# Splitting the vector engine's long attention steps into half-width pieces, moving the variance clamp to the scalar engine, and reordering the denominator sums and running-max tiles

A Trainium2 kernel in raw Bass, reviewed for correctness before it was run.

## The reference

~~~python
import numpy as np
import jax
import jax.numpy as jnp
def _softmax(x, axis=-1):
    return jax.nn.softmax(x, axis=axis)
def _gelu(x):
    return jax.nn.gelu(x, approximate=True)
def _silu(x):
    return jax.nn.silu(x)
def _sigmoid(x):
    return jax.nn.sigmoid(x)
def _layernorm(x, axis=-1, eps=1e-05):
    m = jnp.mean(x, axis=axis, keepdims=True)
    v = jnp.var(x, axis=axis, keepdims=True)
    return (x - m) / jnp.sqrt(v + eps)
def _scatter_add(tgt, idx, src, axis=0):
    return tgt.at[idx].add(src)
def _segment_sum(src, seg, n):
    return jax.ops.segment_sum(src, seg, n)
kernel_name = 'mk_xattn_seq_d1_seqx_r2_7c8501'
def setup_inputs(seed: int=0):
    np.random.seed(seed)
    _w = jnp.asarray
    def _rec_inputs():
        import jax
        import jax.numpy as jnp
        _rk = jax.random.key(seed)
        x = -0.0002928 + 1 * jax.random.normal(jax.random.fold_in(_rk, 1), (8, 512, 1024), jnp.float32)
        _lenS = 512 - jax.random.randint(jax.random.fold_in(_rk, 7), (8,), 0, max(1, 512 // 4) + 1, jnp.int32)
        _lenS2 = 512 - jax.random.randint(jax.random.fold_in(_rk, 8), (8,), 0, max(1, 512 // 4) + 1, jnp.int32)
        _ctx_2048P = jax.random.normal(jax.random.fold_in(_rk, 12), (8, 16, 1024), jnp.float32)
        _ctx_2048c = jax.random.dirichlet(jax.random.fold_in(_rk, 512), 0.3 * jnp.ones((16,), jnp.float32), (8, 512))
        _ctx_2048t = jnp.einsum('bsk,bkd->bsd', _ctx_2048c, _ctx_2048P)
        _ctx_2048t = _ctx_2048t * jax.lax.rsqrt(jnp.mean(jnp.square(_ctx_2048t)) + 1e-12) * 0.953939
        ctx_2048 = -1.39393e-06 + 0.999914 * (_ctx_2048t + 0.3 * jax.random.normal(jax.random.fold_in(_rk, 612), (8, 512, 1024), jnp.float32))
        _validS = jnp.arange(512)[None, :] < _lenS[:, None]
        _validS2 = jnp.arange(512)[None, :] < _lenS2[:, None]
        _causal = jnp.tril(jnp.ones((512, 512), dtype=bool))
        mask_Bx1x2048_bf1 = jnp.ones((8, 1, 1024), dtype=bool)
        return (x, ctx_2048, mask_Bx1x2048_bf1)
    x, ctx_2048, mask_Bx1x2048_bf1 = _rec_inputs()
    def _L0_xattn_setup():
        import jax, jax.numpy as jnp
        import numpy as np
        import math
        N_HEADS = 16
        EPS = 1e-05
        def _masked_instance_norm(x, mask):
            m = mask.astype(x.dtype)
            x = x * m
            n_valid = jnp.sum(m, axis=-1, keepdims=True)
            mean = jnp.sum(x, axis=-1, keepdims=True) / n_valid
            var = jnp.sum(x * x, axis=-1, keepdims=True) / n_valid - mean * mean
            x = (x - mean) / jnp.sqrt(jax.nn.relu(var) + EPS)
            return x * m
        key = jax.random.key(seed)
        ks = jax.random.split(key, 8)
        bs, c, t1, t2 = (2, 512, 1024, 1024)
        s = 1.0 / math.sqrt(c)
        return {'x': jax.random.normal(ks[0], (bs, c, t1), jnp.float32), 'mask': jnp.ones((bs, 1, t1), jnp.bool_), 'kv': jax.random.normal(ks[1], (bs, c, t2), jnp.float32), 'kv_mask': jnp.ones((bs, 1, t2), jnp.bool_), 'Wq': jax.random.normal(ks[2], (c, c), jnp.float32) * s, 'bq': jnp.zeros((c,), jnp.float32), 'Wk': jax.random.normal(ks[3], (c, c), jnp.float32) * s, 'bk': jnp.zeros((c,), jnp.float32), 'Wv': jax.random.normal(ks[4], (c, c), jnp.float32) * s, 'bv': jnp.zeros((c,), jnp.float32)}
    _L0_xattn_all = _L0_xattn_setup()
    _L0_xattn_in = {k: v for k, v in _L0_xattn_all.items() if k in ('Wq', 'bq', 'Wk', 'bk', 'Wv', 'bv')}
    del _L0_xattn_all
    return {'x': x, 'ctx_2048': ctx_2048, 'mask_Bx1x2048_bf1': mask_Bx1x2048_bf1, 'L0_xattn_Wq': _L0_xattn_in['Wq'], 'L0_xattn_bq': _L0_xattn_in['bq'], 'L0_xattn_Wk': _L0_xattn_in['Wk'], 'L0_xattn_bk': _L0_xattn_in['bk'], 'L0_xattn_Wv': _L0_xattn_in['Wv'], 'L0_xattn_bv': _L0_xattn_in['bv']}
def reference(x, ctx_2048, mask_Bx1x2048_bf1, L0_xattn_Wq, L0_xattn_bq, L0_xattn_Wk, L0_xattn_bk, L0_xattn_Wv, L0_xattn_bv):
    import jax
    import jax.numpy as jnp
    def _L0_xattn_ref(x, mask, kv, kv_mask, Wq, bq, Wk, bk, Wv, bv):
        import jax, jax.numpy as jnp
        import numpy as np
        import math
        N_HEADS = 16
        EPS = 1e-05
        def _masked_instance_norm(x, mask):
            m = mask.astype(x.dtype)
            x = x * m
            n_valid = jnp.sum(m, axis=-1, keepdims=True)
            mean = jnp.sum(x, axis=-1, keepdims=True) / n_valid
            var = jnp.sum(x * x, axis=-1, keepdims=True) / n_valid - mean * mean
            x = (x - mean) / jnp.sqrt(jax.nn.relu(var) + EPS)
            return x * m
        bs, c, t1 = x.shape
        h = N_HEADS
        d = c // h
        scale = 1.0 / math.sqrt(d)
        q = jnp.einsum('oc,bct->bot', Wq, x) + bq[None, :, None]
        k = jnp.einsum('oc,bct->bot', Wk, kv) + bk[None, :, None]
        v = jnp.einsum('oc,bct->bot', Wv, kv) + bv[None, :, None]
        q = q.reshape(bs, h, d, t1).transpose(0, 1, 3, 2)
        k = k.reshape(bs, h, d, -1)
        v = v.reshape(bs, h, d, -1).transpose(0, 1, 3, 2)
        attn = jnp.einsum('bhqd,bhdk->bhqk', q * scale, k)
        attn = jnp.where(kv_mask[:, :, None, :], attn, -jnp.inf)
        attn = jax.nn.softmax(attn, axis=-1)
        mean = jnp.einsum('bhqk,bhkd->bhqd', attn, v)
        ex2 = jnp.einsum('bhqk,bhkd->bhqd', attn, v * v)
        std = jnp.sqrt(jax.nn.relu(ex2 - mean * mean))
        mean = mean.transpose(0, 1, 3, 2).reshape(bs, c, t1)
        std = std.transpose(0, 1, 3, 2).reshape(bs, c, t1)
        xn = _masked_instance_norm(x, mask)
        out = (xn * std + mean) * mask.astype(x.dtype)
        return out
    x = _L0_xattn_ref(x, mask_Bx1x2048_bf1, ctx_2048, mask_Bx1x2048_bf1, L0_xattn_Wq, L0_xattn_bq, L0_xattn_Wk, L0_xattn_bk, L0_xattn_Wv, L0_xattn_bv)
    return x
_drawn_inputs = setup_inputs
def setup_inputs(seed=0):
    import zlib
    import numpy as np
    out = dict(_drawn_inputs(seed))
    spreads = {'L0_xattn_bq': (0.0, 0.281), 'L0_xattn_bk': (0.0, 0.8), 'L0_xattn_bv': (0.0, 0.1)}
    factors = {}
    for name, (base, spread) in spreads.items():
        noise = np.random.default_rng([zlib.crc32(name.encode()), seed]).standard_normal(out[name].shape)
        drawn = base * np.exp(spread * noise) if base else spread * noise
        out[name] = jnp.asarray(drawn.astype(out[name].dtype))
    for name, factor in factors.items():
        out[name] = (out[name] * factor).astype(out[name].dtype)
    return out
~~~

## The kernel before

This version passed the check below.

Parts that the change does not touch are left out, as marked.

~~~python
from contextlib import ExitStack
import concourse.bass as bass
from concourse import mybir
F32 = mybir.dt.float32
F32R = mybir.dt.float32r
U8 = mybir.dt.uint8
ALU = mybir.AluOpType
ACT = mybir.ActivationFunctionType
AX_X = mybir.AxisListType.X
P = 128
EPS = 1e-5
MASKED = 2.0 ** 127
def wait(eng, sem, value):
    if isinstance(value, int) and value <= 0:
        return
    eng.wait_ge(sem, value)
def settled_wait(eng, sem, value):
    wait(eng, sem, value)
    if not isinstance(value, int):
        eng.nop(nofuse=True)
def project(nc, x, kv, mask, wqT, bq, wkT, bk, wvT, bv, scratch, norm_ab):
    B, C, T = x.shape
    CT = C // P
    TT = T // P
    HALF = 512
    NH = T // HALF
    HD = 32
    HEADS = C // HD
    BANKS = 8
    TILES = CT * NH
    TPB = 2 * TILES + TT
    assert TPB % BANKS == 0 and CT == 4 and NH == 2
    q_hi, q_lo, k_hi, k_lo, v_t, mask_f, mask_b = scratch
    with ExitStack() as ctx:
        def sb(name, shape, dt):
            return ctx.enter_context(nc.sbuf_tensor(name, shape, dt))
        def sem(name):
            return ctx.enter_context(nc.semaphore(name))
# ... lines 39 to 62 left out
        ps = [ctx.enter_context(nc.psum_tensor(f"proj{i}", [P, HALF], F32)) for i in range(BANKS)]
# ... lines 64 to 92 left out
        def _(sp):
# ... lines 94 to 104 left out
            def load_inputs(b, src, first):
                for r in range(CT):
                    if first == 0:
                        if isinstance(b, int) and b == 0:
                            sp.wait_ge(w_lo_done, 3 if r < 2 else 2)
                        else:
                            sp.wait_ge(lo_done, 8 * b - 3 + r)
# ... lines 112 to 156 left out
        def _(act):
# ... lines 158 to 161 left out
            def split(b, first):
                for r in range(CT):
                    wait(act, mm_done, TPB * b - TPB + TILES if first == 0 else TPB * b)
                    act.wait_ge(raw_in[r], 32 * b + (16 if first == 0 else 32))
                    act.activation(in_hi[:, first + r, :], raw[:, r, :], ACT.Copy).then_inc(hi_done, 1)
                    if first == 0:
# ... lines 168 to 196 left out
        def _(dve):
            for j in range(3):
                dve.wait_ge(w_hi_done, j + 1)
                half = raw[:, 2 * (j % 2):2 * (j % 2) + 2, :].rearrange("p s (c o) -> p (s c) o", o=C)
                dve.tensor_tensor(w_lo[:, j, :, :], half, w_hi[:, j, :, :].bitcast(F32),
                                  ALU.subtract).then_inc(w_lo_done, 1)
            def take_mask(b):
                settled_wait(dve, mask_in, 16 * b + 16)
# ... lines 205 to 208 left out
                dve.tensor_scalar(mask_row[:, :], mask_sb[0:1, :], MASKED, -MASKED, ALU.mult,
                                  ALU.add).then_inc(maskrow_done, 1)
                dve.tensor_reduce(nval[:, bass.ds(b, 1)], mask_sb[:, :], AX_X, ALU.add).then_inc(nval_done, 1)
            def split(b, first):
                if first == 0:
                    take_mask(b)
                for r in range(CT):
                    dve.wait_ge(hi_done, 8 * b + first + r + 1)
                    wait(dve, mm_done, TPB * b - TPB + TILES if first == 0 else TPB * b)
                    dve.tensor_tensor(in_lo[:, first + r, :], raw[:, r, :], in_hi[:, first + r, :].bitcast(F32),
                                      ALU.subtract).then_inc(lo_done, 1)
                    if first == 0:
                        settled_wait(dve, sq_done, 4 * b + r)
# ... lines 222 to 224 left out
                        dve.tensor_tensor_reduce(xm[:, :], raw[:, r, :], mask_sb[:, :], 1.0, 0.0, ALU.mult,
                                                 ALU.add, sum4[:, r:r + 1]).then_inc(xm_done, 1)
                if first == 0:
                    dve.wait_ge(xm_done, 4 * b + 4)
                    dve.tensor_copy(sums[:, bass.ds(b * CT, CT)], sum4[:, :]).then_inc(stat_done, 1)
                    settled_wait(dve, sq_done, 4 * b + 4)
                    dve.tensor_copy(sqs[:, bass.ds(b * CT, CT)], sq4[:, :]).then_inc(stat_done, 1)
            def evacuate_lo(b, n):
                for i in range(TILES):
# ... lines 234 to 239 left out
                    dve.scalar_tensor_tensor(out_lo[:, o % 2, cols], ps[t % BANKS][:, :], bqk[:, n, o:o + 1],
                                             out_hi[:, o % 2, cols].bitcast(F32), ALU.add,
                                             ALU.subtract).then_inc(evac_done, 1)
            def evacuate_v(b):
                for i in range(TT):
# ... lines 245 to 247 left out
                    dve.tensor_tensor(v_sb[:, :, i, :], ps[t % BANKS][:, :].rearrange("p (h d) -> p h d", d=HD),
                                      bv_sb[:, :].rearrange("p (h d) -> p h d", d=HD),
                                      ALU.add).then_inc(evac_done, 1)
            dve.wait_ge(consts_in, 48)
            split(0, 0)
# ... lines 253 to 267 left out
            def grouped(t):
                return t[:, :].rearrange("p (b c) -> p b c", c=CT)
            dve.tensor_tensor(grouped(mean), grouped(sums), by_batch, ALU.mult).then_inc(chain, 1)
            dve.tensor_tensor(grouped(var), grouped(sqs), by_batch, ALU.mult).then_inc(chain, 1)
            dve.wait_ge(chain, 3)
            dve.tensor_tensor(mean2[:, :], mean[:, :], mean[:, :], ALU.mult).then_inc(chain, 1)
            dve.wait_ge(chain, 4)
            dve.tensor_tensor(sqs[:, :], var[:, :], mean2[:, :], ALU.subtract).then_inc(root, 1)
            dve.wait_ge(root, 1)
            dve.tensor_scalar(var[:, :], sqs[:, :], 0.0, EPS, ALU.max, ALU.add).then_inc(chain, 1)
            dve.wait_ge(root, 2)
            dve.reciprocal(norm_ab[:, 0, :], mean2[:, :]).then_inc(chain, 1)
            dve.wait_ge(chain, 6)
            dve.scalar_tensor_tensor(norm_ab[:, 1, :], mean[:, :], -1.0, norm_ab[:, 0, :], ALU.mult,
                                     ALU.mult).then_inc(chain, 1)
            dve.wait_ge(chain, 7)
        @block.tensor
        def _(pe):
            pe.wait_ge(w_lo_done, 3)
            def products(b, t, pairs):
                wait(pe, evac_done, TPB * b + t - BANKS + 1)
                for n, (lhsT, rhs) in enumerate(pairs):
                    mm = pe.matmul(ps[t % BANKS][:, :], lhsT, rhs, start=(n == 0), stop=(n == len(pairs) - 1))
                mm.then_inc(mm_done, 1)
            def parts(a_hi, a_lo, b_hi, b_lo):
                return [(a_hi, b_hi), (a_hi, b_lo), (a_lo, b_hi)]
            def body(b, last=False):
                for n in range(2):
                    pe.wait_ge(lo_done, 8 * b + 4 + 4 * n)
                    for i in range(TILES):
                        out = slice((i // NH) * P, (i // NH + 1) * P)
                        cols = slice((i % NH) * HALF, (i % NH + 1) * HALF)
                        pairs = []
                        for c in range(CT):
                            pairs += parts(w_hi[:, n, c, out], w_lo[:, n, c, out],
                                           in_hi[:, 4 * n + c, cols], in_lo[:, 4 * n + c, cols])
                        products(b, TILES * n + i, pairs)
                for i in range(TT):
                    rows = slice(i * P, (i + 1) * P)
                    pairs = []
                    for c in range(CT):
                        pairs += parts(in_hi[:, 4 + c, rows], in_lo[:, 4 + c, rows],
                                       w_hi[:, 2, c, :], w_lo[:, 2, c, :])
                    products(b, 2 * TILES + i, pairs)
            over_batches(pe, body)
def attend(nc, x, out, ident_in, scratch, sum_rows, recip_rows, norm_ab):
    B, C, T = x.shape
    HD = 32
    GH = P // HD
    NG = B * C // P
    KT = T // P
    QH = 512
    SCALE = float(HD) ** -0.5
    MASK_ROW, MAX_ROW, ROWS = 3 * HD, 3 * HD + 1, 3 * HD + 3
    MACROS = 8
    assert GH == 4 and KT == 8 and T == 2 * QH
    q_hi, q_lo, k_hi, k_lo, v_t, mask_f, mask_b = scratch
    x_rows = x.rearrange("b c t -> (b c) t")
    out_rows = out.rearrange("b c t -> (b c) t")
    with ExitStack() as ctx:
        def sb(name, shape, dt):
            return ctx.enter_context(nc.sbuf_tensor(name, shape, dt))
        def psum(name, shape):
            return ctx.enter_context(nc.psum_tensor(name, shape, F32))
        def sem(name):
            return ctx.enter_context(nc.semaphore(name))
        q_sb = sb("q_sb", [P, GH, T], F32R)
        k_sb = sb("k_sb", [P, GH, T], F32R)
        v_sb = sb("v_sb_", [P, GH, KT * HD], F32)
        vv_sb = sb("vv_sb", [P, GH, KT, 2 * HD], F32)
        probs = sb("probs", [P, 4, KT, QH], F32)
        added = sb("added", [P, 2, GH, 2, QH], F32)
        pv_sb = sb("pv_sb", [P, 2, T], F32)
        mean_a = sb("mean_a", [P, T], F32)
# ... lines 342 to 345 left out
        sq_raw = sb("sq_raw", [P, T], F32)
        mean = sb("mean_", [P, T], F32)
        sq = sb("sq", [P, T], F32)
        std = sb("std", [P, T], F32)
        x_sb = sb("x_sb", [P, T], F32)
        recip = sb("recip", [P, T], F32)
        sum_sb = sb("sum_sb", [P, T], F32)
        sum_c = sb("sum_c", [P, GH, T // P], F32)
        recip_c = sb("recip_c", [P, GH, T // P], F32)
        recip_m = sb("recip_m", [P, GH, T // P], F32)
        mask_c = sb("mask_c", [P, T // P], F32)
        negmax2 = sb("negmax2", [P, 2, KT], F32)
        negmax = sb("negmax", [P, KT], F32)
        negmax_parts = sb("negmax_parts", [P, 2 * KT], F32)
        negmax_rows = sb("negmax_rows", [2 * KT, P], F32R)
        ab = sb("ab", [P, 2], F32)
        ones = sb("ones", [P, HD], F32)
        ident = sb("ident", [P, P], F32)
        score = psum("score", [P, 2, 2 * QH])
        qk_max = psum("qk_max", [P, T])
        pv = psum("pv", [P, 2, QH])
        consts = sem("consts")
        qk_in = [sem(f"qk_in{i}") for i in range(GH)]
        v_in = [sem(f"v_in{i}") for i in range(GH)]
        maxrow_in = [sem(f"maxrow_in{i}") for i in range(GH)]
        max_ready = sem("max_ready")
        max_taken = sem("max_taken")
        negmax_done = sem("negmax_done")
        parts_hi = sem("parts_hi")
        parts_done = sem("parts_done")
# ... lines 376 to 381 left out
        pv_taken = sem("pv_taken")
        first_added = sem("first_added")
        last_added = sem("last_added")
        all_added = sem("all_added")
        regrouped = [sem(f"regrouped{i}") for i in range(2)]
        sums_ready = sem("sums_ready")
        sums_taken = sem("sums_taken")
        sums_stored = sem("sums_stored")
        sums_in = sem("sums_in")
        recip_done = sem("recip_done")
# ... lines 392 to 396 left out
        meansq_done = sem("meansq_done")
        var_done = sem("var_done")
        relu_done = sem("relu_done")
        std_done = sem("std_done")
        x_in = sem("x_in")
        ab_done = sem("ab_done")
        xn_done = sem("xn_done")
        prod_done = sem("prod_done")
        out_done = sem("out_done")
        out_stored = sem("out_stored")
        block = ctx.enter_context(nc.Block())
        LAST = NG - 1
        def over_groups(eng, body):
            for g in range(3):
                body(g)
            with eng.Fori(3, LAST) as g:
                body(g)
            body(LAST)
        def is_last(g):
            return isinstance(g, int) and g == LAST
        def exists(f):
            return not isinstance(f, int) or f >= 0
        def has_head(g, j):
            return not (is_last(g) and j >= GH)
        @block.sync
        def _(sp):
            sp.dma_start(ident[:, :], ident_in).then_inc(consts, 16)
            def load_head(g, j):
# ... lines 425 to 427 left out
                for part, (q_src, k_src) in enumerate(((q_hi, k_hi), (q_hi, k_lo), (q_lo, k_hi))):
                    at = slice(part * HD, (part + 1) * HD)
                    sp.dma_start(q_sb[at, s, :].bitcast(F32), q_src[rows, :]).then_inc(qk_in[s], 16)
                    sp.dma_start(k_sb[at, s, :].bitcast(F32), k_src[rows, :]).then_inc(qk_in[s], 16)
                sp.dma_start(k_sb[MASK_ROW:MASK_ROW + 1, s, :].bitcast(F32),
                             mask_b[bass.ds(gg, 1), :]).then_inc(qk_in[s], 16)
                wait(sp, vsq_ready, 2 * (4 * g + j - GH + 1))
                sp.dma_start(v_sb[:, s, :], v_t[bass.ds(gg * P, P), s * KT * HD:(s + 1) * KT * HD]
                             ).then_inc(v_in[s], 16)
            def load_maxrow(g, j):
                s = j % GH
                sp.wait_ge(rows_done, 4 * g + j + 1)
                for n in range(2):
                    sp.dma_start(q_sb[MAX_ROW + n:MAX_ROW + n + 1, s, :].bitcast(F32).rearrange(
                                     "a (t q) -> a t q", q=P),
                                 negmax_rows[n * KT:(n + 1) * KT, :].bitcast(F32)).then_inc(maxrow_in[s], 16)
            def regroup(g, j):
                jj = j % GH
                settled_wait(sp, pv_taken, 2 * (4 * g + j + 1))
                if jj == 0:
                    wait(sp, folded, 2 * (g + j // GH))
                for n, dst in enumerate((mean_a, sq_a, mean_b, sq_b)):
                    sp.dma_start(dst[jj * HD:(jj + 1) * HD, :], pv_sb[n * HD:(n + 1) * HD, j % 2, :]
                                 ).then_inc(regrouped[j % 2], 16)
            def sums_to_queries(f):
                sp.wait_ge(sums_taken, f + 1)
                sp.dma_start(sum_rows[bass.ds(f * GH, GH), :], sum_sb[0:P:HD, :]).then_inc(sums_stored, 16)
                sp.wait_ge(sums_stored, 16 * (f + 1))
                wait(sp, recipm_done, f)
                sp.dma_start(sum_c[:, :, :], sum_rows[bass.ds(f * GH, GH), :].rearrange(
                    "h (p e) -> p h e", p=P)).then_inc(sums_in, 16)
                sp.dma_start(mask_c[:, :], mask_f[bass.ds(f, 1), :].rearrange(
                    "a (p e) -> p (a e)", p=P)).then_inc(sums_in, 16)
            def recip_to_channels(f):
                sp.wait_ge(recipm_done, f + 1)
# ... lines 463 to 465 left out
                wait(sp, scaled, 2 * f)
                for h in range(GH):
                    sp.dma_start(recip[h * HD:(h + 1) * HD, :],
                                 recip_rows[bass.ds(f * GH + h, 1), :].broadcast_to([HD, T])
                                 ).then_inc(recip_in, 16)
            def load_x(f):
                wait(sp, out_stored, 16 * f)
                sp.dma_start(x_sb[:, :], x_rows[bass.ds(f * P, P), :]).then_inc(x_in, 16)
            def store_out(f):
                sp.wait_ge(out_done, f + 1)
                sp.dma_start(out_rows[bass.ds(f * P, P), :], x_sb[:, :]).then_inc(out_stored, 16)
            sp.wait_ge(consts, 16 + 3)
            for j in range(3):
                load_head(0, j)
            load_maxrow(0, 0)
            def body(g):
                for j in range(GH):
                    if has_head(g, j + 1):
                        load_maxrow(g, j + 1)
                    if has_head(g, j + 3):
                        load_head(g, j + 3)
                    if j or exists(g - 1):
                        regroup(g if j else g - 1, j - 1 if j else GH - 1)
                    if j == 0 and exists(g - 1):
                        sums_to_queries(g - 1)
                    if j == 1 and exists(g - 1):
                        recip_to_channels(g - 1)
                    if j == 1 and exists(g - 2):
                        store_out(g - 2)
                    if j == 2 and exists(g - 1):
                        load_x(g - 1)
            over_groups(sp, body)
            regroup(LAST, GH - 1)
            sums_to_queries(LAST)
            recip_to_channels(LAST)
            store_out(LAST - 1)
            load_x(LAST)
            store_out(LAST)
            sp.wait_ge(out_stored, 16 * NG)
        @block.tensor
        def _(pe):
            pe.wait_ge(consts, 16 + 3)
            def max_tile(g, j, n, half):
                s = j % GH
                if n == 0 and half == 0:
                    pe.wait_ge(qk_in[s], 7 * 16 * (g + j // GH + 1))
                wait(pe, max_taken, 2 * KT * (4 * g + j) + 2 * n + half - 1)
                cols = slice(half * QH, (half + 1) * QH)
                pe.matmul(qk_max[:, cols], q_sb[0:MAX_ROW, s, n * P:(n + 1) * P],
                          k_sb[0:MAX_ROW, s, cols], start=True, stop=True).then_inc(max_ready, 1)
            def turn(g, j):
                pe.wait_ge(parts_done, 4 * g + j + 1)
                wait(pe, pv_taken, 2 * (4 * g + j - 1))
                pe.transpose(pv[0:2 * KT, 1, 0:P], negmax_parts[:, :], ident[:, :]).then_inc(turned, 1)
            def scores(g, j, m):
                if m == 0:
                    pe.wait_ge(maxrow_in[j], 32 * (g + 1))
                wait(pe, probs_ready, MACROS * (4 * g + j) + m - 1)
                for n in range(2):
                    kt = 2 * (m % 4) + n
                    mm = pe.matmul(score[:, m % 2, n * QH:(n + 1) * QH], k_sb[0:ROWS, j, kt * P:(kt + 1) * P],
                                   q_sb[0:ROWS, j, (m // 4) * QH:(m // 4 + 1) * QH], start=True, stop=True)
                mm.then_inc(score_ready, 1)
            def products(g, j, m):
                head, half = 4 * g + j, m // 4
                pe.wait_ge(probs_ready, MACROS * head + m + 1)
                if m == 0:
                    pe.wait_ge(vsq_ready, 2 * (head + 1))
                if m % 4 == 0:
                    wait(pe, pv_taken, 2 * head + half - 1)
                if m == 4 and has_head(g, j + 1):
                    pe.wait_ge(rows_done, head + 2)
                for n in range(2):
                    kt = 2 * (m % 4) + n
                    mm = pe.matmul(pv[64 * n:64 * n + 64, half, :], vv_sb[:, j, kt, :],
                                   probs[:, (2 * j + half) % 4, kt, :], start=(m % 4 == 0), stop=(m % 4 == 3))
                mm.then_inc(pv_done, 1)
            def sums(f):
                pe.wait_ge(all_added, 8 * f + 8)
                for half in range(2):
                    for part in range(2):
                        for h in range(GH):
                            mm = pe.matmul(qk_max[h * HD:(h + 1) * HD, half * QH:(half + 1) * QH], ones[:, :],
                                           added[:, half, h, part, :], start=(part == 0), stop=(part == 1))
                mm.then_inc(sums_ready, 1)
            for n in range(KT):
                for half in range(2):
                    max_tile(0, 0, n, half)
            turn(0, 0)
            for n in range(KT):
                for half in range(2):
                    max_tile(0, 1, n, half)
            def body(g):
                for j in range(GH):
                    for m in range(MACROS):
                        scores(g, j, m)
                        if m:
                            products(g, j, m - 1)
                        elif j:
                            products(g, j - 1, MACROS - 1)
                        elif exists(g - 1):
                            products(g - 1, GH - 1, MACROS - 1)
                        if m == 2 and has_head(g, j + 1):
                            turn(g, j + 1)
                        if j == 0 and m == 4 and exists(g - 1):
                            pe.wait_ge(max_taken, 2 * KT * (4 * g + 2) + 2 * m)
                            sums(g - 1)
                            pe.wait_ge(sums_taken, g)
                        if has_head(g, j + 2):
                            for half in range(2):
                                max_tile(g, j + 2, m, half)
            over_groups(pe, body)
            products(LAST, GH - 1, MACROS - 1)
            sums(LAST)
        @block.scalar
        def _(act):
            def square_v(g, j):
                s = j % GH
                act.wait_ge(v_in[s], 16 * (g + j // GH + 1))
                wait(act, pv_done, MACROS * (4 * g + j - GH + 1))
                v = v_sb[:, s, :].rearrange("p (k d) -> p k d", d=HD)
                act.activation(vv_sb[:, s, :, 0:HD], v, ACT.Copy).then_inc(vsq_ready, 1)
                act.activation(vv_sb[:, s, :, HD:2 * HD], v, ACT.Square).then_inc(vsq_ready, 1)
            def exp(g, j, m):
                head, half = 4 * g + j, m // 4
                unit = 2 * head + half
                act.wait_ge(score_ready, MACROS * head + m + 1)
                if m % 4 == 0:
                    wait(act, all_added, unit - 3)
                kt = 2 * (m % 4)
                act.activation(probs[:, (2 * j + half) % 4, kt:kt + 2, :].rearrange("p k q -> p (k q)"),
                               score[:, m % 2, :], ACT.Exp, scale=SCALE).then_inc(probs_ready, 1)
            def take_pv(g, j, half):
                head = 4 * g + j
                act.wait_ge(pv_done, MACROS * head + 4 * half + 4)
                if half == 0:
                    wait(act, regrouped[j % 2], 64 * (2 * g + j // 2))
                act.activation(pv_sb[:, j % 2, half * QH:(half + 1) * QH], pv[:, half, :],
                               ACT.Copy).then_inc(pv_taken, 1)
            def mean_squared(f):
                act.wait_ge(scaled, 2 * f + 2)
                wait(act, prod_done, f)
                act.activation(std[:, :], mean[:, :], ACT.Square).then_inc(meansq_done, 1)
            def normalise(f):
                act.wait_ge(x_in, 16 * (f + 1))
                act.wait_ge(ab_done, 2 * (f + 1))
                act.activation(x_sb[:, :], x_sb[:, :], ACT.Identity, bias=ab[:, 1:2],
                               scale=ab[:, 0:1]).then_inc(xn_done, 1)
            def root(f):
                act.wait_ge(relu_done, f + 1)
                act.activation(std[:, :], sq[:, :], ACT.Sqrt).then_inc(std_done, 1)
            square_v(0, 0)
            def body(g):
                for j in range(GH):
                    for m in range(MACROS):
                        exp(g, j, m)
                        if m == 1 and j:
                            take_pv(g, j - 1, 1)
                        if m == 1 and not j and exists(g - 1):
                            take_pv(g - 1, GH - 1, 1)
                        if m == 5:
                            take_pv(g, j, 0)
                        if m == 6 and has_head(g, j + 1):
                            square_v(g, j + 1)
                        if j == 0 and m == 4 and exists(g - 2):
                            root(g - 2)
                        if j == 3 and m == 2 and exists(g - 1):
                            mean_squared(g - 1)
                        if j == 3 and m == 4 and exists(g - 1):
                            normalise(g - 1)
            over_groups(act, body)
            take_pv(LAST, GH - 1, 1)
            root(LAST - 1)
            mean_squared(LAST)
            normalise(LAST)
            root(LAST)
        @block.vector
        def _(dve):
            dve.memset(q_sb[MASK_ROW:ROWS, :, :].bitcast(F32), 1.0).then_inc(consts, 1)
            dve.memset(k_sb[MASK_ROW:ROWS, :, :].bitcast(F32), 1.0).then_inc(consts, 1)
            dve.memset(ones[:, :], 1.0).then_inc(consts, 1)
            def take_max(g, j, n):
                head = 4 * g + j
                for half in range(2):
                    dve.wait_ge(max_ready, 2 * KT * head + 2 * n + half + 1)
                    if n == 0 and half == 0:
                        wait(dve, negmax_done, head)
                    dve.tensor_reduce(negmax2[:, half, n:n + 1], qk_max[:, half * QH:(half + 1) * QH], AX_X,
                                      ALU.max, negate=True).then_inc(max_taken, 1)
            def split_max(g, j):
                head = 4 * g + j
                settled_wait(dve, max_taken, 2 * KT * (head + 1))
                wait(dve, parts_done, head)
                dve.tensor_tensor(negmax[:, :], negmax2[:, 0, :], negmax2[:, 1, :],
                                  ALU.min).then_inc(negmax_done, 1)
                dve.wait_ge(negmax_done, head + 1)
                wait(dve, turned, head)
                dve.tensor_copy(negmax_parts[:, 0:KT].bitcast(F32R), negmax[:, :]).then_inc(parts_hi, 1)
                dve.wait_ge(parts_hi, head + 1)
                dve.tensor_tensor(negmax_parts[:, KT:2 * KT].bitcast(F32R), negmax[:, :], negmax_parts[:, 0:KT],
                                  ALU.subtract).then_inc(parts_done, 1)
            def take_rows(g, j):
                head = 4 * g + j
                dve.wait_ge(turned, head + 1)
                if j:
                    dve.wait_ge(maxrow_in[j - 1], 32 * (g + 1))
                dve.tensor_copy(negmax_rows[:, :], pv[0:2 * KT, 1, 0:P]).then_inc(rows_done, 1)
            def add_first(g, j, half):
                unit = 8 * g + 2 * j + half
                dve.wait_ge(pv_done, 4 * unit + 2)
                exps = probs[:, (2 * j + half) % 4, :, :].rearrange("p k q -> p (k q)")
                dve.tensor_tensor(exps[:, 0:2 * QH], exps[:, 0:2 * QH], exps[:, 2 * QH:4 * QH],
                                  ALU.add).then_inc(first_added, 1)
            def take_sums(f):
                dve.wait_ge(sums_ready, f + 1)
                wait(dve, sums_stored, 16 * f)
                dve.tensor_copy(sum_sb[:, :], qk_max[:, :]).then_inc(sums_taken, 1)
            def invert(f):
                settled_wait(dve, sums_in, 32 * (f + 1))
                wait(dve, recipm_done, f)
                dve.reciprocal(recip_c[:, :, :], sum_c[:, :, :]).then_inc(recip_done, 1)
                settled_wait(dve, recip_done, f + 1)
                wait(dve, recip_stored, 16 * f)
                dve.tensor_tensor(recip_m[:, :, :], recip_c[:, :, :],
                                  mask_c[:, :].rearrange("p (a e) -> p a e", a=1).broadcast_to([P, GH, T // P]),
                                  ALU.mult).then_inc(recipm_done, 1)
            def take_ab(f):
                wait(dve, xn_done, f)
                for n in range(2):
                    dve.tensor_copy(ab[:, n:n + 1], norm_ab[:, n, bass.ds(f, 1)]).then_inc(ab_done, 1)
            def variance(f):
                dve.wait_ge(meansq_done, f + 1)
                dve.tensor_tensor(sq[:, :], sq[:, :], std[:, :], ALU.subtract).then_inc(var_done, 1)
            def relu(f):
                dve.wait_ge(var_done, f + 1)
                dve.tensor_scalar(sq[:, :], sq[:, :], 0.0, None, ALU.max).then_inc(relu_done, 1)
            def times_std(f):
                dve.wait_ge(std_done, f + 1)
                dve.wait_ge(xn_done, f + 1)
                dve.tensor_tensor(x_sb[:, :], x_sb[:, :], std[:, :], ALU.mult).then_inc(prod_done, 1)
            def plus_mean(f):
                dve.wait_ge(prod_done, f + 1)
                dve.tensor_tensor(x_sb[:, :], x_sb[:, :], mean[:, :], ALU.add).then_inc(out_done, 1)
            for n in range(KT):
                take_max(0, 0, n)
            split_max(0, 0)
            take_rows(0, 0)
            for n in range(KT):
                take_max(0, 1, n)
            def body(g):
                for j in range(GH):
                    if has_head(g, j + 1):
                        split_max(g, j + 1)
                    for m in range(MACROS):
                        if has_head(g, j + 2):
                            take_max(g, j + 2, m)
                        if m == 1 and has_head(g, j + 1):
                            take_rows(g, j + 1)
                        if j == 0 and m == 3 and exists(g - 1):
                            take_sums(g - 1)
                        if m == 3:
                            add_first(g, j, 0)
                        if m == 7:
                            add_first(g, j, 1)
                        if j == 0 and m == 5 and exists(g - 2):
                            times_std(g - 2)
                        if j == 1 and m == 1 and exists(g - 2):
                            plus_mean(g - 2)
                        if j == 1 and m == 5 and exists(g - 1):
                            invert(g - 1)
                            take_ab(g - 1)
                        if j == 3 and m == 4 and exists(g - 1):
                            variance(g - 1)
                        if j == 3 and m == 5 and exists(g - 1):
                            relu(g - 1)
            over_groups(dve, body)
            times_std(LAST - 1)
            plus_mean(LAST - 1)
            take_sums(LAST)
            invert(LAST)
            take_ab(LAST)
            variance(LAST)
            relu(LAST)
            times_std(LAST)
            plus_mean(LAST)
        @block.gpsimd
        def _(pool):
            def add_last(g, j, half):
                unit = 8 * g + 2 * j + half
                pool.wait_ge(pv_done, 4 * unit + 4)
                exps = probs[:, (2 * j + half) % 4, :, :].rearrange("p k q -> p (k q)")
                pool.tensor_tensor(exps[:, 4 * QH:6 * QH], exps[:, 4 * QH:6 * QH], exps[:, 6 * QH:8 * QH],
                                   ALU.add).then_inc(last_added, 1)
                pool.wait_ge(last_added, unit + 1)
                pool.wait_ge(first_added, unit + 1)
                if j == 0:
                    wait(pool, sums_ready, g)
                pool.tensor_tensor(added[:, half, j, :, :].rearrange("p k q -> p (k q)"), exps[:, 0:2 * QH],
                                   exps[:, 4 * QH:6 * QH], ALU.add).then_inc(all_added, 1)
            def fold(f):
                for s in regrouped:
                    pool.wait_ge(s, 128 * (f + 1))
                wait(pool, scaled, 2 * f)
                pool.tensor_tensor(mean_raw[:, :], mean_a[:, :], mean_b[:, :], ALU.add).then_inc(folded, 1)
                pool.tensor_tensor(sq_raw[:, :], sq_a[:, :], sq_b[:, :], ALU.add).then_inc(folded, 1)
            def divide(f):
                pool.wait_ge(recip_in, 64 * (f + 1))
                pool.wait_ge(folded, 2 * (f + 1))
                wait(pool, out_done, f)
                pool.tensor_tensor(mean[:, :], mean_raw[:, :], recip[:, :], ALU.mult).then_inc(scaled, 1)
                pool.tensor_tensor(sq[:, :], sq_raw[:, :], recip[:, :], ALU.mult).then_inc(scaled, 1)
            def body(g):
                for j in range(GH):
                    if j:
                        add_last(g, j - 1, 1)
                    elif exists(g - 1):
                        add_last(g - 1, GH - 1, 1)
                    add_last(g, j, 0)
                    if j == 0 and exists(g - 1):
                        fold(g - 1)
                    if j == 2 and exists(g - 1):
                        divide(g - 1)
            over_groups(pool, body)
            add_last(LAST, GH - 1, 1)
            fold(LAST)
            divide(LAST)
def cross_attention(nc, x, kv, mask, wqT, bq, wkT, bk, wvT, bv, ident_in, out):
    B, C, T = x.shape
    groups = B * C // P
    def dram(name, shape):
        return nc.dram_tensor(name, shape, F32, kind="Internal").ap()
# ... lines 797 to 800 left out
    with nc.sbuf_tensor("norm_ab", [P, 2, groups], F32) as norm_ab:
        project(nc, x, kv, mask, wqT, bq, wkT, bk, wvT, bv, scratch, norm_ab)
        attend(nc, x, out, ident_in, scratch, sum_rows, recip_rows, norm_ab)
def kernel(x, ctx_2048, mask_Bx1x2048_bf1, L0_xattn_Wq, L0_xattn_bq, L0_xattn_Wk, L0_xattn_bk, L0_xattn_Wv,
# ... lines 805 to 821 left out
    args = [nc.dram_tensor(n, a.shape, mybir.dt.from_np(a.dtype), kind="ExternalInput").ap()
            for n, a in arrays.items()]
    out = nc.dram_tensor("out", arrays["x"].shape, F32, kind="ExternalOutput").ap()
# ... lines 825 to 827 left out
~~~

## The change

The change breaks the vector engine's long operations into 512-column pieces and spreads them over neighbouring macro steps, so that running-max reductions are not held behind them. The softmax denominators are produced and taken one PSUM bank at a time, so each bank returns to the max tiles as soon as it is free. The max tile of the first half is issued ahead of the value products, and the variance clamp moves to ScalarE as a Relu. Semaphore targets are rescaled where one increment becomes two.

~~~diff
--- before.py
+++ after.py
@@ -449,9 +449,9 @@
                 for n, dst in enumerate((mean_a, sq_a, mean_b, sq_b)):
                     sp.dma_start(dst[jj * HD:(jj + 1) * HD, :], pv_sb[n * HD:(n + 1) * HD, j % 2, :]
                                  ).then_inc(regrouped[j % 2], 16)
             def sums_to_queries(f):
-                sp.wait_ge(sums_taken, f + 1)
+                sp.wait_ge(sums_taken, 2 * f + 2)
                 sp.dma_start(sum_rows[bass.ds(f * GH, GH), :], sum_sb[0:P:HD, :]).then_inc(sums_stored, 16)
                 sp.wait_ge(sums_stored, 16 * (f + 1))
                 wait(sp, recipm_done, f)
                 sp.dma_start(sum_c[:, :, :], sum_rows[bass.ds(f * GH, GH), :].rearrange(
@@ -471,9 +471,9 @@
             def load_x(f):
                 wait(sp, out_stored, 16 * f)
                 sp.dma_start(x_sb[:, :], x_rows[bass.ds(f * P, P), :]).then_inc(x_in, 16)
             def store_out(f):
-                sp.wait_ge(out_done, f + 1)
+                sp.wait_ge(out_done, 2 * f + 2)
                 sp.dma_start(out_rows[bass.ds(f * P, P), :], x_sb[:, :]).then_inc(out_stored, 16)
             sp.wait_ge(consts, 16 + 3)
             for j in range(3):
                 load_head(0, j)
@@ -539,16 +539,17 @@
                     kt = 2 * (m % 4) + n
                     mm = pe.matmul(pv[64 * n:64 * n + 64, half, :], vv_sb[:, j, kt, :],
                                    probs[:, (2 * j + half) % 4, kt, :], start=(m % 4 == 0), stop=(m % 4 == 3))
                 mm.then_inc(pv_done, 1)
-            def sums(f):
+            def sums(f, maxima):
                 pe.wait_ge(all_added, 8 * f + 8)
                 for half in range(2):
+                    pe.wait_ge(max_taken, maxima - 1 + half)
                     for part in range(2):
                         for h in range(GH):
                             mm = pe.matmul(qk_max[h * HD:(h + 1) * HD, half * QH:(half + 1) * QH], ones[:, :],
                                            added[:, half, h, part, :], start=(part == 0), stop=(part == 1))
-                mm.then_inc(sums_ready, 1)
+                    mm.then_inc(sums_ready, 1)
             for n in range(KT):
                 for half in range(2):
                     max_tile(0, 0, n, half)
             turn(0, 0)
@@ -558,26 +559,29 @@
             def body(g):
                 for j in range(GH):
                     for m in range(MACROS):
                         scores(g, j, m)
+                        with_sums = j == 0 and m == 4 and exists(g - 1)
+                        if with_sums:
+                            sums(g - 1, 2 * KT * (4 * g + 2) + 2 * m)
+                            pe.wait_ge(sums_taken, 2 * g - 1)
+                        if has_head(g, j + 2):
+                            max_tile(g, j + 2, m, 0)
                         if m:
                             products(g, j, m - 1)
                         elif j:
                             products(g, j - 1, MACROS - 1)
                         elif exists(g - 1):
                             products(g - 1, GH - 1, MACROS - 1)
                         if m == 2 and has_head(g, j + 1):
                             turn(g, j + 1)
-                        if j == 0 and m == 4 and exists(g - 1):
-                            pe.wait_ge(max_taken, 2 * KT * (4 * g + 2) + 2 * m)
-                            sums(g - 1)
-                            pe.wait_ge(sums_taken, g)
+                        if with_sums:
+                            pe.wait_ge(sums_taken, 2 * g)
                         if has_head(g, j + 2):
-                            for half in range(2):
-                                max_tile(g, j + 2, m, half)
+                            max_tile(g, j + 2, m, 1)
             over_groups(pe, body)
             products(LAST, GH - 1, MACROS - 1)
-            sums(LAST)
+            sums(LAST, 2 * KT * (4 * LAST + 4))
         @block.scalar
         def _(act):
             def square_v(g, j):
                 s = j % GH
@@ -603,15 +607,18 @@
                 act.activation(pv_sb[:, j % 2, half * QH:(half + 1) * QH], pv[:, half, :],
                                ACT.Copy).then_inc(pv_taken, 1)
             def mean_squared(f):
                 act.wait_ge(scaled, 2 * f + 2)
-                wait(act, prod_done, f)
+                wait(act, prod_done, 2 * f)
                 act.activation(std[:, :], mean[:, :], ACT.Square).then_inc(meansq_done, 1)
             def normalise(f):
                 act.wait_ge(x_in, 16 * (f + 1))
                 act.wait_ge(ab_done, 2 * (f + 1))
                 act.activation(x_sb[:, :], x_sb[:, :], ACT.Identity, bias=ab[:, 1:2],
                                scale=ab[:, 0:1]).then_inc(xn_done, 1)
+            def relu(f):
+                act.wait_ge(var_done, 2 * (f + 1))
+                act.activation(sq[:, :], sq[:, :], ACT.Relu).then_inc(relu_done, 1)
             def root(f):
                 act.wait_ge(relu_done, f + 1)
                 act.activation(std[:, :], sq[:, :], ACT.Sqrt).then_inc(std_done, 1)
             square_v(0, 0)
@@ -632,27 +639,30 @@
                         if j == 3 and m == 2 and exists(g - 1):
                             mean_squared(g - 1)
                         if j == 3 and m == 4 and exists(g - 1):
                             normalise(g - 1)
+                        if j == 0 and m == 1 and exists(g - 2):
+                            relu(g - 2)
             over_groups(act, body)
             take_pv(LAST, GH - 1, 1)
+            relu(LAST - 1)
             root(LAST - 1)
             mean_squared(LAST)
             normalise(LAST)
+            relu(LAST)
             root(LAST)
         @block.vector
         def _(dve):
             dve.memset(q_sb[MASK_ROW:ROWS, :, :].bitcast(F32), 1.0).then_inc(consts, 1)
             dve.memset(k_sb[MASK_ROW:ROWS, :, :].bitcast(F32), 1.0).then_inc(consts, 1)
             dve.memset(ones[:, :], 1.0).then_inc(consts, 1)
-            def take_max(g, j, n):
+            def take_max(g, j, n, half):
                 head = 4 * g + j
-                for half in range(2):
-                    dve.wait_ge(max_ready, 2 * KT * head + 2 * n + half + 1)
-                    if n == 0 and half == 0:
-                        wait(dve, negmax_done, head)
-                    dve.tensor_reduce(negmax2[:, half, n:n + 1], qk_max[:, half * QH:(half + 1) * QH], AX_X,
-                                      ALU.max, negate=True).then_inc(max_taken, 1)
+                dve.wait_ge(max_ready, 2 * KT * head + 2 * n + half + 1)
+                if n == 0 and half == 0:
+                    wait(dve, negmax_done, head)
+                dve.tensor_reduce(negmax2[:, half, n:n + 1], qk_max[:, half * QH:(half + 1) * QH], AX_X,
+                                  ALU.max, negate=True).then_inc(max_taken, 1)
             def split_max(g, j):
                 head = 4 * g + j
                 settled_wait(dve, max_taken, 2 * KT * (head + 1))
                 wait(dve, parts_done, head)
@@ -669,18 +679,19 @@
                 dve.wait_ge(turned, head + 1)
                 if j:
                     dve.wait_ge(maxrow_in[j - 1], 32 * (g + 1))
                 dve.tensor_copy(negmax_rows[:, :], pv[0:2 * KT, 1, 0:P]).then_inc(rows_done, 1)
-            def add_first(g, j, half):
+            def add_first(g, j, half, n):
                 unit = 8 * g + 2 * j + half
                 dve.wait_ge(pv_done, 4 * unit + 2)
-                exps = probs[:, (2 * j + half) % 4, :, :].rearrange("p k q -> p (k q)")
-                dve.tensor_tensor(exps[:, 0:2 * QH], exps[:, 0:2 * QH], exps[:, 2 * QH:4 * QH],
-                                  ALU.add).then_inc(first_added, 1)
+                exps = probs[:, (2 * j + half) % 4, :, :]
+                dve.tensor_tensor(exps[:, n, :], exps[:, n, :], exps[:, 2 + n, :], ALU.add).then_inc(first_added, 1)
             def take_sums(f):
-                dve.wait_ge(sums_ready, f + 1)
-                wait(dve, sums_stored, 16 * f)
-                dve.tensor_copy(sum_sb[:, :], qk_max[:, :]).then_inc(sums_taken, 1)
+                for half in range(2):
+                    cols = slice(half * QH, (half + 1) * QH)
+                    dve.wait_ge(sums_ready, 2 * f + half + 1)
+                    wait(dve, sums_stored, 16 * f)
+                    dve.tensor_copy(sum_sb[:, cols], qk_max[:, cols]).then_inc(sums_taken, 1)
             def invert(f):
                 settled_wait(dve, sums_in, 32 * (f + 1))
                 wait(dve, recipm_done, f)
                 dve.reciprocal(recip_c[:, :, :], sum_c[:, :, :]).then_inc(recip_done, 1)
@@ -692,63 +703,70 @@
             def take_ab(f):
                 wait(dve, xn_done, f)
                 for n in range(2):
                     dve.tensor_copy(ab[:, n:n + 1], norm_ab[:, n, bass.ds(f, 1)]).then_inc(ab_done, 1)
-            def variance(f):
+            def variance(f, half):
+                cols = slice(half * QH, (half + 1) * QH)
                 dve.wait_ge(meansq_done, f + 1)
-                dve.tensor_tensor(sq[:, :], sq[:, :], std[:, :], ALU.subtract).then_inc(var_done, 1)
-            def relu(f):
-                dve.wait_ge(var_done, f + 1)
-                dve.tensor_scalar(sq[:, :], sq[:, :], 0.0, None, ALU.max).then_inc(relu_done, 1)
-            def times_std(f):
+                dve.tensor_tensor(sq[:, cols], sq[:, cols], std[:, cols], ALU.subtract).then_inc(var_done, 1)
+            def times_std(f, half):
+                cols = slice(half * QH, (half + 1) * QH)
                 dve.wait_ge(std_done, f + 1)
                 dve.wait_ge(xn_done, f + 1)
-                dve.tensor_tensor(x_sb[:, :], x_sb[:, :], std[:, :], ALU.mult).then_inc(prod_done, 1)
-            def plus_mean(f):
-                dve.wait_ge(prod_done, f + 1)
-                dve.tensor_tensor(x_sb[:, :], x_sb[:, :], mean[:, :], ALU.add).then_inc(out_done, 1)
+                dve.tensor_tensor(x_sb[:, cols], x_sb[:, cols], std[:, cols], ALU.mult).then_inc(prod_done, 1)
+            def plus_mean(f, half):
+                cols = slice(half * QH, (half + 1) * QH)
+                dve.wait_ge(prod_done, 2 * f + half + 1)
+                dve.tensor_tensor(x_sb[:, cols], x_sb[:, cols], mean[:, cols], ALU.add).then_inc(out_done, 1)
             for n in range(KT):
-                take_max(0, 0, n)
+                for half in range(2):
+                    take_max(0, 0, n, half)
             split_max(0, 0)
             take_rows(0, 0)
             for n in range(KT):
-                take_max(0, 1, n)
+                for half in range(2):
+                    take_max(0, 1, n, half)
             def body(g):
                 for j in range(GH):
                     if has_head(g, j + 1):
                         split_max(g, j + 1)
                     for m in range(MACROS):
+                        if j == 0 and m == 4 and exists(g - 1):
+                            take_sums(g - 1)
                         if has_head(g, j + 2):
-                            take_max(g, j + 2, m)
-                        if m == 1 and has_head(g, j + 1):
+                            take_max(g, j + 2, m, 0)
+                            take_max(g, j + 2, m, 1)
+                        if m == 2 and has_head(g, j + 1):
                             take_rows(g, j + 1)
-                        if j == 0 and m == 3 and exists(g - 1):
-                            take_sums(g - 1)
-                        if m == 3:
-                            add_first(g, j, 0)
+                        if m == 3 or m == 4:
+                            add_first(g, j, 0, m - 3)
                         if m == 7:
-                            add_first(g, j, 1)
-                        if j == 0 and m == 5 and exists(g - 2):
-                            times_std(g - 2)
-                        if j == 1 and m == 1 and exists(g - 2):
-                            plus_mean(g - 2)
+                            add_first(g, j, 1, 0)
+                        if m == 0 and (j or exists(g - 1)):
+                            add_first(g if j else g - 1, (j - 1) % GH, 1, 1)
+                        if j == 0 and m in (5, 6) and exists(g - 2):
+                            times_std(g - 2, m - 5)
+                        if j == 1 and m in (1, 2) and exists(g - 2):
+                            plus_mean(g - 2, m - 1)
                         if j == 1 and m == 5 and exists(g - 1):
                             invert(g - 1)
                             take_ab(g - 1)
-                        if j == 3 and m == 4 and exists(g - 1):
-                            variance(g - 1)
-                        if j == 3 and m == 5 and exists(g - 1):
-                            relu(g - 1)
+                        if j == 3 and m in (5, 6) and exists(g - 1):
+                            variance(g - 1, m - 5)
             over_groups(dve, body)
-            times_std(LAST - 1)
-            plus_mean(LAST - 1)
+            add_first(LAST, GH - 1, 1, 1)
+            for half in range(2):
+                times_std(LAST - 1, half)
+            for half in range(2):
+                plus_mean(LAST - 1, half)
             take_sums(LAST)
             invert(LAST)
             take_ab(LAST)
-            variance(LAST)
-            relu(LAST)
-            times_std(LAST)
-            plus_mean(LAST)
+            for half in range(2):
+                variance(LAST, half)
+            for half in range(2):
+                times_std(LAST, half)
+                plus_mean(LAST, half)
         @block.gpsimd
         def _(pool):
             def add_last(g, j, half):
                 unit = 8 * g + 2 * j + half
@@ -756,11 +774,11 @@
                 exps = probs[:, (2 * j + half) % 4, :, :].rearrange("p k q -> p (k q)")
                 pool.tensor_tensor(exps[:, 4 * QH:6 * QH], exps[:, 4 * QH:6 * QH], exps[:, 6 * QH:8 * QH],
                                    ALU.add).then_inc(last_added, 1)
                 pool.wait_ge(last_added, unit + 1)
-                pool.wait_ge(first_added, unit + 1)
+                pool.wait_ge(first_added, 2 * unit + 2)
                 if j == 0:
-                    wait(pool, sums_ready, g)
+                    wait(pool, sums_ready, 2 * g)
                 pool.tensor_tensor(added[:, half, j, :, :].rearrange("p k q -> p (k q)"), exps[:, 0:2 * QH],
                                    exps[:, 4 * QH:6 * QH], ALU.add).then_inc(all_added, 1)
             def fold(f):
                 for s in regrouped:
@@ -770,9 +788,9 @@
                 pool.tensor_tensor(sq_raw[:, :], sq_a[:, :], sq_b[:, :], ALU.add).then_inc(folded, 1)
             def divide(f):
                 pool.wait_ge(recip_in, 64 * (f + 1))
                 pool.wait_ge(folded, 2 * (f + 1))
-                wait(pool, out_done, f)
+                wait(pool, out_done, 2 * f)
                 pool.tensor_tensor(mean[:, :], mean_raw[:, :], recip[:, :], ALU.mult).then_inc(scaled, 1)
                 pool.tensor_tensor(sq[:, :], sq_raw[:, :], recip[:, :], ALU.mult).then_inc(scaled, 1)
             def body(g):
                 for j in range(GH):
~~~

## The check

The check is the build for the chip, then a run in the instruction-level simulator with its race detector on. The run must end, and the outputs must be finite and agree with the reference within bounds. The ways it can end:

A. it passes
B. a data race: two accesses to the same memory (SBUF, PSUM or DRAM) that nothing orders, a PSUM bank conflict among them
C. a semaphore race: a wait that different increments can meet, or an increment or clear that is not ordered with a wait and can change what the wait sees
D. deadlock or hang: instructions wait on each other for ever, whether the build finds the cycle, the simulator stops, or the run times out
E. NaN or inf turns up in an output or on the way
F. wrong values: finite, but they differ from the reference by more than the check allows
G. a read of memory that was never written or still holds another tile's data, or an access out of bounds
H. the build refuses the kernel: no space, an operand or instruction that the hardware rules do not allow, or a check of the builder such as low-precision accumulation
I. the chip stops the program with an error

## The review, before the run

Notation: (g, j, m) is group, head and macro; there are 32 groups, so LAST is 31.

**`qk_max`, PE against DVE (highest risk).** Each half is one PSUM bank. At (g,0,4), 16(4g+2)+8 max tiles have been issued. The last half-0 tile is (m=3, half 0), whose reduction brings `max_taken` to 16(4g+2)+7. That is exactly `maxima - 1 + half` for half 0, and half 1 waits for +8.

After the sums, `pe.wait_ge(sums_taken, 2 * g - 1)` guards max tile half 0, and `2 * g` guards half 1. `take_sums(g-1)` supplies increments 2g-1 and 2g in that order. DVE now takes the sums before `take_max(g, 2, 4, 0)`, matching PE. The final `sums(LAST, 2*KT*(4*LAST+4))` waits for 2047 and then 2048, the true total. Concurrent DVE reads and PE writes always fall in different banks.

**Deadlock from moving sums and max tile 0 ahead of `products`.** `sums(g-1)` needs `all_added` 8g.
- Its last unit needs `pv_done` 32g, from products issued at (g,0,0).
- It also needs `first_added` 16g, from `add_first(g-1, 3, 1, 1)` at DVE (g,0,0). Neither needs the delayed `products(g,0,3)`.
- DVE reaches `take_sums` after `add_first(g,0,0,0)`, which needs `products(g,0,1)`, issued at m=2.
- For other m, max tile (m,0) needs tile (m-1,0) taken. DVE work ahead of that needs products no later than m-3 of the same head, or of the previous head. All are already issued.
- `take_rows` at m=2 follows `turn` and max tile (2,1) on PE. The half-1 products wait for `rows_done` only at m=5.

**`probs` and `first_added`.** Each unit gets two increments in unit order: m=3 and 4, then m=7 and the next head's m=0. The tail `add_first(LAST, GH - 1, 1, 1)` completes 512. Pool waits for `2 * unit + 2`. Both pieces wait for `pv_done` 4u+2, covering kt 0..3. The ring's `all_added, unit-3` wait is unchanged; a half-1 slot is next needed two heads later at m=4, well after the delayed piece.

**`added`.** Pool's `wait(pool, sums_ready, 2 * g)` covers both halves of the preceding group's sums.

**`sum_sb`.** SP waits for `2 * f + 2`, and each half's overwrite waits for `sums_stored`. Safe.

**`sq` and `std`.** Variance halves raise `var_done` to 2f+2. ACT `relu` waits for `2 * (f + 1)`, then `root` waits for `relu_done`. `mean_squared` waits for `prod_done` 2f before overwriting `std`. Pool `divide` waits for `out_done` 2f, which follows the root through `std_done` and `prod_done`, so it also orders the new Relu's in-place write.

ACT's relu(g-2) at (g,0,1) needs DVE (g-1,3,6), which depends on nothing later in ACT. The tail runs relu(30), root(30), mean_squared(31), relu(31), root(31), agreeing with the DVE tail.

**`x_sb` and `mean`.** `plus_mean` half h waits for `prod_done` 2f+h+1. This holds both in the loop order and in the interleaved LAST order. `store_out` waits for `2 * f + 2`. Safe.

**Coverage.** take_sums, variance, relu, times_std and plus_mean each run once per group 0..31, counting static bodies, the loop and tails. All call sites use the new signatures.

**Semaphore ownership.** Every rescaled semaphore has one incrementing engine. `relu_done` moves wholly from DVE to ACT.

**Shapes and build.** `exps[:, n, :]` is [128, 512] on all operands. Column slices are legal and cover both halves, so nothing unwritten is read. Relu has the same call form as the existing Square and Sqrt. Register expressions have the same form as before.

**Numerics.** The same fp32 operations run on the same elements, and Relu equals max with 0. The Trainium skill's page "ScalarE: Activation LUTs" lists relu as a filler in every table set, with a tight error budget.

**Least trusted.** The (g,0,4) handover of `qk_max`, where a one-count error would race or stall. The counts close. A smaller doubt is `settled_wait`, whose extra nop has no stated reason. The changed waits follow forms that were unsettled before.

Chances: A 87%, B 4%, C 2%, D 3%, E 0.5%, F 1%, G 0.5%, H 1.5%, I 0.5%.

Forecast: A

## The result

The version passed the check.

## Why

The run passed, so the orders below held in the simulator. Each slip named here is reasoned from the code and was not run.

**The `qk_max` banks.** Max tile k waits for `max_taken` k-1, which means the previous tile in its own bank has been reduced. At group g, head 0, macro 4, sixteen tiles for each of 4g+2 heads and eight more have been issued. `pe.wait_ge(max_taken, maxima - 1 + half)` therefore asks for 16(4g+2)+7 before bank 0 is overwritten and one more before bank 1. A target one lower for half 0 would let the ones-matmul write while DVE may still be reducing tile (3, half 0): a race on one PSUM bank.

In the other direction, `pe.wait_ge(sums_taken, 2 * g - 1)` stands before max tile (4, 0) and `pe.wait_ge(sums_taken, 2 * g)` before max tile (4, 1). `take_sums(g - 1)` gives exactly these two values, in that order.

**The order on DVE at macro 4.** On PE the sums stand before max tile (4, 0). On DVE `take_sums(g - 1)` stands before `take_max(g, j + 2, m, 0)` of that macro; before the change it stood in macro 3, also ahead of it. Had DVE put the macro-4 `take_max` first, it would have waited for a tile that PE holds back until `sums_taken` rises, and that rise would have stood later on DVE: a deadlock.

**Sums ahead of `products(g, 0, 3)`.** `sums(g - 1)` waits for `all_added` 8g. The last unit is 8g-1. Pool needs `pv_done` 32g for it, which `products(g - 1, GH - 1, MACROS - 1)` gives at macro 0. It also needs `first_added` 16g, completed by the delayed piece on DVE at macro 0. DVE passes `add_first(g, 0, 0, 0)` on its way to `take_sums`; its target 4·8g+2 comes from `products(g, 0, 1)`, issued at macro 2. Had that piece waited for 4·8g+4, its source would be `products(g, 0, 3)`. That call stands after the sums on PE, so the engines would have stopped.

**The last piece of the last unit.** 256 units with two pieces each make 512. `add_first(LAST, GH - 1, 1, 1)` brings the final one, before `take_sums(LAST)`. Left out, or moved behind `take_sums`, Pool would wait at 511 and PE would never start `sums(LAST)`.

**Rescaled targets.** ACT's `relu` waits for `2 * (f + 1)`. With the old f+1, the first half alone would meet it for group 0, and earlier groups would meet it for every later one. In the tail `relu(LAST)` could then touch columns that variance was still writing. `divide` waits for `out_done` 2f. With the old f, target 2 would be met by group 0's two halves, so the wait would no longer cover `plus_mean` of group 1, which reads `mean`. The overwrite would then be ordered through `recip_in` and `invert(2)`, which merely stands later on DVE than that `plus_mean`. `store_out`, `mean_squared`, `sums_to_queries` and Pool's `sums_ready` wait were doubled in the same way.

**The tail's interleave.** For LAST, `plus_mean` half 0 stands before `times_std` half 1. Its target 2f+half+1 is 63, which `times_std` half 0 just before it gives. A uniform 2f+2 would make DVE wait for its own later instruction.

**Numbers.** Each half runs the same operations on the same columns, and Relu replaces a max with 0, so the values keep their meaning.

**Not settled.** No timing is shown, so whether the split shortens the run is open. No run leaves out any single wait, so which waits are needed rests on the code. The printed version has lines left out.

## On a chip

The Trainium skill's page "ScalarE: Activation LUTs" gives exp and sqrt loose error budgets, and lists relu in every table set. The simulator pass leaves open the real overlap of engines on PSUM banks, although the code orders each bank of `qk_max` by semaphore. No chip run is shown.

## The review in hindsight

The forecast was right. The deciding step was counting both directions of the `qk_max` handover: `maxima - 1 + half` against the 16(4g+2)+8 tiles issued, and 2g-1 and 2g against the two increments of `take_sums`. With the order of `take_sums` and `take_max` at macro 4, that closed the race and the likeliest deadlock together.

It also followed the delayed products back: the sums need units only up to 8g-1, and of group g's products DVE on the way there needs none later than `products(g, 0, 1)`. That is the question a reordering of PE work raises, and it was answered from the call order.

The tails were counted too: 512 pieces, 2047 and 2048 max tiles, and the interleaved `times_std` and `plus_mean` of LAST. The review listed the other doubled targets briefly, without showing what the old values would have let through, but each of them checks out. The doubt about the nop in `settled_wait` led nowhere, and the review gave it little weight.

## What to carry to other kernels

When one instruction is split into pieces that each increment a semaphore, recompute every waiter on every engine, and count the last piece in the tail after the loop. When work moves ahead of other work on an in-order engine, list what the moved wait needs and check that none of it comes from the instruction it has jumped over. Where a PSUM tensor spans several banks, a handover that goes bank by bank needs a target of its own for each bank in both directions, so check each one; the Trainium skill's page "PSUM — Partial Sum Buffer" advises guarding by bank and quadrant.
